# A change to a kernel

A Trainium2 kernel in Tile. Each change is traced through the code before it is run; then its result is given, and at the end why.

## The inputs

From the reference program:

~~~python
kernel_name = 'mk_prb_d1_jaxref_r4_a31bfd'
_drawn_inputs = setup_inputs
def setup_inputs(seed: int=0):
    np.random.seed(seed)
    _w = jnp.asarray
    def _L0_attn_setup():
        import jax, jax.numpy as jnp
        import numpy as np
        import math
        B, L, D_MODEL = (2, 512, 256)
        NUM_HEADS = 16
        FEATURE_DIM = 16
        HEAD_DIM = D_MODEL // NUM_HEADS
        EPS = 1e-12
        def taylor_exp(x):
            d = x.shape[-1]
            r2 = math.sqrt(2.0)
            rd = math.sqrt(d)
            rrd = math.sqrt(rd)
            x2 = (x[..., :, None] * x[..., None, :]).reshape(*x.shape[:-1], d * d) / r2
            ones = jnp.ones_like(x[..., :1])
            return jnp.concatenate([ones, x / rrd, x2 / rd], axis=-1)
        key = jax.random.key(seed)
        k0, k1, k2, k3, k4 = jax.random.split(key, 5)
        hidden_states = jax.random.normal(k0, (B, L, D_MODEL), dtype=jnp.float32)
        s = 1.0 / math.sqrt(D_MODEL)
        Wq = jax.random.normal(k1, (FEATURE_DIM * NUM_HEADS, D_MODEL), dtype=jnp.float32) * s
        Wk = jax.random.normal(k2, (FEATURE_DIM * NUM_HEADS, D_MODEL), dtype=jnp.float32) * s
        Wv = jax.random.normal(k3, (NUM_HEADS * HEAD_DIM, D_MODEL), dtype=jnp.float32) * s
        Wo = jax.random.normal(k4, (D_MODEL, NUM_HEADS * HEAD_DIM), dtype=jnp.float32) * s
        return {'hidden_states': hidden_states, 'Wq': Wq, 'Wk': Wk, 'Wv': Wv, 'Wo': Wo}
    _L0_attn_in = _L0_attn_setup()
    def _L0_ffn_setup():
        import jax, jax.numpy as jnp
        import numpy as np
        E = 8
        TOP_K = 2
        DIM = 256
        HID = 512
        key = jax.random.key(seed)
        k1, k2, k3, k4, k5 = jax.random.split(key, 5)
        s = 0.02
        x = jax.random.normal(k1, (2, 512, DIM), dtype=jnp.float32)
        Wg = jax.random.normal(k2, (DIM, E), dtype=jnp.float32) * s
        W1 = jax.random.normal(k3, (E, DIM, HID), dtype=jnp.float32) * s
        W2 = jax.random.normal(k4, (E, DIM, HID), dtype=jnp.float32) * s
        W3 = jax.random.normal(k5, (E, HID, DIM), dtype=jnp.float32) * s
        return {'x': x, 'Wg': Wg, 'W1': W1, 'W2': W2, 'W3': W3}
    _L0_ffn_in = _L0_ffn_setup()
    _d = {'L0_attn_hidden_states': _L0_attn_in['hidden_states'], 'L0_attn_Wq': _L0_attn_in['Wq'], 'L0_attn_Wk': _L0_attn_in['Wk'], 'L0_attn_Wv': _L0_attn_in['Wv'], 'L0_attn_Wo': _L0_attn_in['Wo'], 'L0_ffn_Wg': _L0_ffn_in['Wg'], 'L0_ffn_W1': _L0_ffn_in['W1'], 'L0_ffn_W2': _L0_ffn_in['W2'], 'L0_ffn_W3': _L0_ffn_in['W3']}
    _x0 = _d['L0_attn_hidden_states']
    _d['L0_attn_hidden_states'] = jax.random.normal(jax.random.fold_in(jax.random.key(seed), 1), (8, 512, 256), dtype=_x0.dtype)
    del _x0
    return _d
def setup_inputs(seed=0):
    import zlib
    import numpy as np
    out = dict(_drawn_inputs(seed))
    spreads = {}
    factors = {'L0_ffn_Wg': 3.884, 'L0_ffn_W1': 3.387, 'L0_ffn_W2': 3.356, 'L0_ffn_W3': 3.354}
    for name, (base, spread) in spreads.items():
        noise = np.random.default_rng([zlib.crc32(name.encode()), seed]).standard_normal(out[name].shape)
        drawn = base * np.exp(spread * noise) if base else spread * noise
        out[name] = jnp.asarray(drawn.astype(out[name].dtype))
    for name, factor in factors.items():
        out[name] = (out[name] * factor).astype(out[name].dtype)
    return out
~~~

## The kernel

This version passes the check below.

~~~python
from contextlib import ExitStack
import concourse.bass as bass
import concourse.tile as tile
from concourse import mybir
from concourse.masks import make_identity
from concourse._compat import with_exitstack
F32 = mybir.dt.float32
FR = mybir.dt.float32r
BF = mybir.dt.bfloat16
I32 = mybir.dt.int32
AF = mybir.ActivationFunctionType
ALU = mybir.AluOpType
AX = mybir.AxisListType
PSUM = bass.MemoryType.PSUM
B, L, D = 8, 512, 256
NH, HD = 16, 16
NT = B * L
NTILE = NT // 128
E, HID = 8, 512
GRP = 384
CAP = 3 * GRP
VW = NH * (HD + 1) + 16
EPS_LN = 1e-5
EPS_DEN = 1e-12
@with_exitstack
def kernel_body(
    ctx: ExitStack,
    tc: tile.TileContext,
    x: bass.AP,
    wqT: bass.AP,
    wkT: bass.AP,
    wvT: bass.AP,
    woT: bass.AP,
    wg: bass.AP,
    w1: bass.AP,
    w2: bass.AP,
    w3: bass.AP,
    out: bass.AP,
    cap: int = CAP,
):
    nc = tc.nc
    ngrp = cap // GRP
    nslot = E * cap
    nrows = nslot + 128
    xf = x.rearrange("b l c -> (b l) c")
    of = out.rearrange("b l c -> (b l) c")
    qd = tc.dram_tile([B, 2, 2, HD, 8, L], F32, name="qd")
    kd = tc.dram_tile([B, 2, HD, 2, 8, L], F32, name="kd")
    vd = tc.dram_tile([B, 128, 4, VW], F32, name="vd")
    yd = tc.dram_tile([B, 4, 128, L], F32, name="yd")
    zd = tc.dram_tile([B, NH, L], F32, name="zd")
    xa = tc.dram_tile([NT, D], F32, name="xa")
    xs = tc.dram_tile([nrows, D], F32, name="xs")
    ys = tc.dram_tile([nrows, D], F32, name="ys")
    wvd = tc.dram_tile([NT, E], F32, name="wvd")
    const = ctx.enter_context(tc.tile_pool(name="const", bufs=1))
    work = ctx.enter_context(ExitStack())
    att = work.enter_context(tc.tile_pool(name="att", bufs=2))
    ps = work.enter_context(tc.tile_pool(name="ps", bufs=2, space=PSUM))
    def ps_sc():
        return ps.tile([128, 512], F32, tag="sc", name="sc", bufs=4)
    def ps_av():
        return ps.tile([128, 512], F32, tag="av", name="av", bufs=2)
    def ps_ms():
        return ps.tile([128, 512], F32, tag="ms", name="ms", bufs=2)
    ident = const.tile([128, 128], F32, name="ident")
    make_identity(nc, ident)
    mask = const.tile([128, 128], F32, name="mask")
    nc.gpsimd.memset(mask, 1.0)
    nc.gpsimd.affine_select(
        mask, mask, pattern=[[1, 128]], compare_op=ALU.is_ge, fill=0.0, base=0, channel_multiplier=-1
    )
    trif = const.tile([128, 128], F32, name="trif")
    nc.vector.tensor_tensor(trif, mask, ident, ALU.subtract)
    tri = const.tile([128, 128], BF, name="tri")
    nc.vector.tensor_copy(tri, trif)
    ones = const.tile([128, 128], BF, name="ones")
    nc.gpsimd.memset(ones, 1.0)
    rowm = const.tile([128, 1], F32, name="rowm")
    nc.vector.tensor_reduce(rowm, ident[:, 16:128:32], AX.X, ALU.add)
    dcon = const.tile([128, B, 4], F32, name="dcon")
    for i in range(4):
        nc.gpsimd.memset(dcon[:, :, i : i + 1], 128.0 * i + 2.0 * EPS_DEN)
    nc.vector.tensor_scalar(dcon, dcon, rowm, None, ALU.mult)
    trash_i = const.tile([128, 1], I32, name="trash_i")
    nc.gpsimd.iota(trash_i, pattern=[[0, 1]], base=nslot, channel_multiplier=1)
    trash = const.tile([128, 1], F32, name="trash")
    nc.vector.tensor_copy(trash, trash_i)
    ew = const.tile([128, E], F32, name="ew")
    eoff = const.tile([128, E], F32, name="eoff")
    for e in range(E):
        nc.gpsimd.memset(ew[:, e : e + 1], float(E - e))
        nc.gpsimd.memset(eoff[:, e : e + 1], float(e * cap))
    zero = const.tile([128, 1024], F32, name="zero")
    nc.gpsimd.memset(zero, 0.0)
    z0 = 0
    while z0 < nrows:
        n = min(512, nrows - z0)
        nc.sync.dma_start(
            xs[z0 : z0 + n].rearrange("(p r) c -> p (r c)", p=128), zero[:, : n * 2]
        )
        z0 += n
    nc.sync.dma_start(ys[nslot:nrows], zero[:, :D])
    woh = const.tile([128, 2, D], FR, name="woh")
    wol = const.tile([128, 2, D], FR, name="wol")
    carry = const.tile([128, 4, B, 4], F32, name="carry")
    wsel = const.tile([128, NTILE, 2], F32, name="wsel")
    loc = const.tile([128, NTILE, 2], I32, name="loc")
    flag = const.tile([128, 1], I32, name="flag")
    def layernorm(pool, xt, xn, n):
        st = pool.tile([128, n, 6], F32, tag="st", name="st")
        mv = pool.tile([128, n, 2], F32, tag="mv", name="mv")
        for t in range(n):
            nc.vector.bn_stats(st[:, t, :], xt[:, t, :])
        for t in range(n):
            nc.vector.bn_aggr(mv[:, t, :], st[:, t, :])
        ve = pool.tile([128, n], F32, tag="ve", name="ve")
        nc.vector.tensor_scalar(ve, mv[:, :, 1], EPS_LN, None, ALU.add)
        sd = pool.tile([128, n], F32, tag="sd", name="sd")
        nc.scalar.activation(sd, ve, AF.Sqrt)
        r0 = pool.tile([128, n], F32, tag="r0", name="r0")
        nc.vector.reciprocal(r0, sd)
        t0 = pool.tile([128, n], F32, tag="t0", name="t0")
        nc.vector.tensor_tensor(t0, r0, r0, ALU.mult)
        nc.vector.tensor_tensor(t0, t0, ve, ALU.mult)
        nc.vector.tensor_scalar(t0, t0, -0.5, 1.5, ALU.mult, ALU.add)
        nc.vector.tensor_tensor(r0, r0, t0, ALU.mult)
        for t in range(n):
            nc.vector.tensor_scalar(
                xn[:, t, :], xt[:, t, :], mv[:, t, 0:1], r0[:, t : t + 1], ALU.subtract, ALU.mult
            )
    def split(hi, lo, src):
        nc.scalar.copy(hi, src)
        nc.vector.tensor_tensor(lo, src, hi.bitcast(F32), ALU.subtract)
    def mm3(acc, pairs):
        n = len(pairs)
        for i, (l, r) in enumerate(pairs):
            nc.tensor.matmul(acc, lhsT=l, rhs=r, start=i == 0, stop=i == n - 1)
    p0 = tc.tile_pool(name="p0", bufs=2)
    p0p = p0.__enter__()
    def load_split(src, rows, cols, hi, lo, name):
        raw = p0p.tile([128, rows, cols], F32, tag="wraw", name=name, bufs=2)
        nc.sync.dma_start(raw, src.rearrange("(k p) o -> p k o", p=128))
        nc.scalar.copy(hi, raw)
        nc.vector.tensor_tensor(lo, raw, hi.bitcast(F32), ALU.subtract)
        return raw
    wvg_h = p0p.tile([128, 2, D + E], FR, name="wvg_h", bufs=1)
    wvg_l = p0p.tile([128, 2, D + E], FR, name="wvg_l", bufs=1)
    wv_raw = load_split(wvT, 2, D, wvg_h[:, :, :D], wvg_l[:, :, :D], "wv_raw")
    wvp = p0p.tile([128, 2, 4, 128], F32, name="wvp", bufs=1)
    nc.gpsimd.memset(wvp, 0.0)
    for k in range(2):
        nc.gpsimd.tensor_copy(
            wvp[:, k].rearrange("p g (r s) -> p (g r) s", s=32)[:, :, :HD],
            wv_raw[:, k].rearrange("p (h d) -> p h d", d=HD),
        )
    load_split(wg, 2, E, wvg_h[:, :, D:], wvg_l[:, :, D:], "wg_raw")
    wqh = p0p.tile([128, 2, D], FR, name="wqh", bufs=1)
    wql = p0p.tile([128, 2, D], FR, name="wql", bufs=1)
    load_split(wqT, 2, D, wqh, wql, "wq_raw")
    wkh = p0p.tile([128, 2, D], FR, name="wkh", bufs=1)
    wkl = p0p.tile([128, 2, D], FR, name="wkl", bufs=1)
    load_split(wkT, 2, D, wkh, wkl, "wk_raw")
    load_split(woT, 2, D, woh, wol, "wo_raw")
    xn = p0p.tile([128, NTILE, D], F32, name="xn", bufs=1)
    lg = p0p.tile([128, NTILE, E], F32, name="lg", bufs=1)
    xsum = p0p.tile([128, 2, B, 4], F32, name="xsum", bufs=1)
    nc.gpsimd.memset(xsum, 0.0)
    for b in range(B):
        xt = p0p.tile([128, 4, D], F32, tag="xt", name="xt")
        nc.sync.dma_start(xt, x[b].rearrange("(t p) c -> p t c", p=128))
        layernorm(p0p, xt, xn[:, 4 * b : 4 * b + 4, :], 4)
        xh = p0p.tile([128, 2, L], FR, tag="xh", name="xh")
        xl = p0p.tile([128, 2, L], FR, tag="xl", name="xl")
        for k in range(2):
            pt = ps_sc()
            for t in range(4):
                nc.tensor.transpose(
                    pt[:, 128 * t : 128 * t + 128], xn[:, 4 * b + t, 128 * k : 128 * k + 128], ident
                )
            split(xh[:, k, :], xl[:, k, :], pt)
            nc.vector.tensor_reduce(
                xsum[:, k, b, 1:4], pt[:, : 3 * 128].rearrange("p (i n) -> p i n", n=128), AX.X, ALU.add
            )
        vst = p0p.tile([128, 4, VW], F32, tag="vst", name="vst")
        nc.gpsimd.memset(vst, 1.0)
        for t in range(4):
            pv = ps_ms()[:, : D + E]
            tk = slice(128 * t, 128 * t + 128)
            mm3(
                pv,
                [
                    (a[:, k, tk], w[:, k, :])
                    for k in range(2)
                    for a, w in ((xh, wvg_h), (xh, wvg_l), (xl, wvg_h))
                ],
            )
            nc.scalar.copy(
                vst[:, t, : NH * (HD + 1)].rearrange("p (h s) -> p h s", s=HD + 1)[:, :, :HD],
                pv[:, :D].rearrange("p (h d) -> p h d", d=HD),
            )
            nc.vector.tensor_copy(lg[:, 4 * b + t, :], pv[:, D:])
        nc.sync.dma_start(vd[b], vst)
        for wh, wl, dst, isq in ((wqh, wql, qd, True), (wkh, wkl, kd, False)):
            for j in range(2):
                pq = ps_sc()
                cs = slice(128 * j, 128 * j + 128)
                mm3(
                    pq,
                    [
                        (w[:, k, cs], a[:, k, :])
                        for k in range(2)
                        for w, a in ((wh, xh), (wh, xl), (wl, xh))
                    ],
                )
                qs = p0p.tile([128, 2, L], FR, tag="qs", name="qs", bufs=3)
                split(qs[:, 0, :], qs[:, 1, :], pq)
                if isq:
                    nc.sync.dma_start(dst[b, j].rearrange("a d p n -> (d p) a n"), qs.bitcast(F32))
                else:
                    for a in range(2):
                        nc.sync.dma_start(dst[b, j, :, a], qs[:, a, :].bitcast(F32))
    for i in range(2):
        nc.vector.tensor_tensor(
            xsum[:, :, :, i + 2], xsum[:, :, :, i + 2], xsum[:, :, :, i + 1], ALU.add
        )
    pc = ps_ms()
    for g in range(4):
        for k in range(2):
            nc.tensor.matmul(
                pc[:, 32 * g : 32 * g + 32],
                lhsT=wvp[:, k, g, :],
                rhs=xsum[:, k].rearrange("p b i -> p (b i)"),
                start=k == 0,
                stop=k == 1,
            )
    nc.vector.tensor_tensor(
        carry.rearrange("p g b i -> p g (b i)"),
        pc[:, :128].rearrange("p (g s) -> p g s", g=4),
        dcon.rearrange("p b i -> p (b i)").unsqueeze(1).to_broadcast([128, 4, 32]),
        ALU.add,
    )
    S3 = [128, NTILE, E]
    def rt(name, shape=S3, dt=F32):
        return p0p.tile(shape, dt, name=name, tag=name, bufs=1)
    def bc_e(t):
        return t.unsqueeze(2).to_broadcast(S3)
    def bc_t(t):
        return t.unsqueeze(1).to_broadcast(S3)
    tmp = rt("tmp")
    tmx = rt("tmx", [128, NTILE])
    v = [rt("v1", [128, NTILE]), rt("v2", [128, NTILE])]
    M = [rt("M1"), rt("M2")]
    lg2 = rt("lg2")
    for s in range(2):
        cur = lg if s == 0 else lg2
        nc.vector.tensor_reduce(v[s], cur, AX.X, ALU.max)
        nc.vector.tensor_tensor(tmp, cur, bc_e(v[s]), ALU.is_equal)
        nc.vector.tensor_tensor(tmp, tmp, bc_t(ew), ALU.mult)
        nc.vector.tensor_reduce(tmx, tmp, AX.X, ALU.max)
        nc.vector.tensor_tensor(M[s], tmp, bc_e(tmx), ALU.is_equal)
        if s == 0:
            nc.vector.scalar_tensor_tensor(lg2, M[0], -3.0e38, lg, ALU.mult, ALU.add)
    sel = rt("sel", S3, BF)
    nc.vector.tensor_tensor(sel, M[0], M[1], ALU.add)
    selr = sel.rearrange("p t e -> p (t e)")
    pr = ps_ms()
    nc.tensor.matmul(pr[:, : NTILE * E], lhsT=tri, rhs=selr, start=True, stop=True)
    pt_ = ps_ms()
    nc.tensor.matmul(pt_[:, : NTILE * E], lhsT=ones, rhs=selr, start=True, stop=True)
    sa = rt("sa")
    sb = rt("sb")
    nc.vector.memset(sa[:, 0:1, :], 0.0)
    nc.vector.tensor_copy(
        sa[:, 1:, :], pt_[:, : (NTILE - 1) * E].rearrange("p (t e) -> p t e", e=E)
    )
    tot = rt("tot", [128, E])
    cur, nxt = sa, sb
    d = 1
    while d < NTILE:
        nc.vector.tensor_copy(nxt[:, :d, :], cur[:, :d, :])
        nc.vector.tensor_tensor(nxt[:, d:, :], cur[:, d:, :], cur[:, : NTILE - d, :], ALU.add)
        cur, nxt = nxt, cur
        d *= 2
    nc.vector.tensor_tensor(
        tot, cur[:, NTILE - 1, :], pt_[:, (NTILE - 1) * E : NTILE * E], ALU.add
    )
    rank = rt("rank")
    nc.vector.tensor_tensor(
        rank, pr[:, : NTILE * E].rearrange("p (t e) -> p t e", e=E), cur, ALU.add
    )
    ovf = rt("ovf")
    nc.vector.tensor_scalar(ovf, rank, float(cap), None, ALU.is_ge)
    slot = rt("slot")
    nc.vector.tensor_tensor(slot, rank, bc_t(eoff), ALU.add)
    nc.vector.tensor_scalar(slot, slot, trash, None, ALU.subtract)
    novf = rt("novf")
    nc.vector.tensor_scalar(novf, ovf, -1.0, 1.0, ALU.mult, ALU.add)
    nc.vector.tensor_tensor(slot, slot, novf, ALU.mult)
    nc.vector.tensor_scalar(slot, slot, trash, None, ALU.add)
    locf = rt("locf", [128, NTILE, 2])
    for s in range(2):
        nc.vector.tensor_tensor(tmp, slot, M[s], ALU.mult)
        nc.vector.tensor_reduce(locf[:, :, s], tmp, AX.X, ALU.add)
    nc.vector.tensor_copy(loc, locf)
    ex = rt("ex", [128, NTILE])
    nc.vector.tensor_tensor(ex, v[1], v[0], ALU.subtract)
    nc.scalar.activation(ex, ex, AF.Exp)
    rd = rt("rd", [128, NTILE])
    nc.vector.tensor_scalar(rd, ex, 1.0, None, ALU.add)
    nc.vector.reciprocal(rd, rd)
    nc.vector.tensor_tensor(ex, ex, rd, ALU.mult)
    wk_ = [rd, ex]
    wov = rt("wov")
    for s in range(2):
        nc.vector.tensor_tensor(tmp, M[s], novf, ALU.mult)
        nc.vector.tensor_reduce(tmx, tmp, AX.X, ALU.add)
        nc.vector.tensor_tensor(wsel[:, :, s], tmx, wk_[s], ALU.mult)
    nc.vector.tensor_tensor(tmp, M[0], bc_e(wk_[0]), ALU.mult)
    nc.vector.tensor_tensor(wov, M[1], bc_e(wk_[1]), ALU.mult)
    nc.vector.tensor_tensor(wov, wov, tmp, ALU.add)
    nc.vector.tensor_tensor(wov, wov, ovf, ALU.mult)
    nc.sync.dma_start(wvd.rearrange("(t p) e -> p t e", p=128), wov)
    nc.vector.tensor_reduce(tmx[:, 0:1], tot, AX.X, ALU.max)
    nc.vector.tensor_scalar(tmx[:, 0:1], tmx[:, 0:1], float(cap), float(NTILE), ALU.is_gt, ALU.mult)
    nc.vector.tensor_copy(flag, tmx[:, 0:1])
    for t in range(NTILE):
        for s in range(2):
            ins = nc.gpsimd.indirect_dma_start(
                out=xs,
                out_offset=bass.IndirectOffsetOnAxis(ap=loc[:, t, s : s + 1], axis=0),
                in_=xn[:, t, :],
                in_offset=None,
            ).ins
            if t or s:
                tc.declare_no_dep(ins, group="dispatch", reason="slots are distinct")
            tc.add_to_no_dep_group("dispatch", ins)
    p0.__exit__(None, None, None)
    def attention(b):
        vt = att.tile([128, 4, VW], F32, tag="vt", name="vt")
        nc.sync.dma_start(vt, vd[b])
        for g in range(4):
            qt = att.tile([128, 2 * L], FR, tag="qt", name="qt", bufs=2)
            kt = att.tile([128, 2 * L], FR, tag="kt", name="kt", bufs=2)
            nc.sync.dma_start(
                qt.bitcast(F32),
                qd[b, :, :, :, 2 * g : 2 * g + 2, :]
                .rearrange("j a d p n -> (j a d) (p n)")
                .unsqueeze(1)
                .to_broadcast([64, 2, 2 * L]),
            )
            for j in range(2):
                for a in range(2):
                    o = 64 * j + 32 * a
                    nc.sync.dma_start(
                        kt[o : o + 32].bitcast(F32),
                        kd[b, j, :, :, 2 * g : 2 * g + 2, :].rearrange("d a p n -> (d a) (p n)"),
                    )
            pav = ps_av()
            for i in range(4):
                w = L - 128 * i
                n0 = min(128 * i, L - 256)
                A = att.tile([128, 4, w], F32, tag="A", name="A", bufs=4)
                for r in range(4):
                    p, j = r // 2, r % 2
                    o = 64 * j
                    psc = ps_sc()
                    nc.tensor.matmul(
                        psc[:, : L - n0],
                        lhsT=kt[o : o + 64, p * L + 128 * i : p * L + 128 * i + 128],
                        rhs=qt[o : o + 64, p * L + n0 : p * L + L],
                        start=True,
                        stop=True,
                    )
                    nc.scalar.activation(
                        A[:, r, :], psc[:, 128 * i - n0 : L - n0], AF.Square, bias=1.0, scale=0.25
                    )
                nc.vector.scalar_tensor_tensor(
                    A[:, :, :128],
                    A[:, :, :128],
                    1.0,
                    mask.unsqueeze(1).to_broadcast([128, 4, 128]),
                    ALU.add,
                    ALU.mult,
                )
                for r in range(4):
                    h = 4 * g + r
                    nc.tensor.matmul(
                        pav[32 * r : 32 * r + 32, 128 * i : L],
                        lhsT=vt[:, i, (HD + 1) * h : (HD + 1) * h + 32],
                        rhs=A[:, r, :],
                        start=i == 0,
                        stop=i == 3,
                    )
            av = att.tile([128, 4, 128], F32, tag="avs", name="avs")
            nc.vector.tensor_tensor(
                av,
                pav.rearrange("p (i n) -> p i n", n=128),
                carry[:, g, b, :].unsqueeze(2).to_broadcast([128, 4, 128]),
                ALU.add,
            )
            nc.sync.dma_start(yd[b, g], av.rearrange("p i n -> p (i n)"))
        den = att.tile([128, 64], F32, tag="den", name="den")
        yh4 = yd[b].rearrange("g (r s) n -> (g r) s n", s=32)
        nc.sync.dma_start(den, yh4[:, HD, :].rearrange("h (q n) -> h q n", n=64))
        nc.vector.reciprocal(den, den)
        nc.sync.dma_start(zd[b].rearrange("h (q n) -> (h q) n", n=64), den)
        yh = att.tile([128, 2, L], FR, tag="yh", name="yh", bufs=1)
        yl = att.tile([128, 2, L], FR, tag="yl", name="yl", bufs=1)
        for f in range(2):
            yn = att.tile([128, L], F32, tag="yn", name="yn")
            nc.sync.dma_start(yn, yh4[8 * f : 8 * f + 8, :HD, :])
            zn = att.tile([128, L], F32, tag="zn", name="zn")
            nc.sync.dma_start(
                zn, zd[b, 8 * f : 8 * f + 8, :].unsqueeze(1).to_broadcast([8, HD, L])
            )
            nc.gpsimd.tensor_tensor(yn, yn, zn, ALU.mult)
            split(yh[:, f, :], yl[:, f, :], yn)
        xr = att.tile([128, 4, D], F32, tag="xr", name="xr", bufs=1)
        nc.sync.dma_start(xr, x[b].rearrange("(t p) c -> p t c", p=128))
        for t in range(4):
            tk = slice(128 * t, 128 * t + 128)
            po = ps_ms()[:, :D]
            mm3(
                po,
                [
                    (a[:, f, tk], w[:, f, :])
                    for f in range(2)
                    for a, w in ((yh, woh), (yh, wol), (yl, woh))
                ],
            )
            nc.vector.tensor_tensor(xr[:, t, :], po, xr[:, t, :], ALU.add)
        nc.sync.dma_start(
            xa[L * b : L * b + L].rearrange("(t p) c -> p t c", p=128), xr
        )
    moe = work.enter_context(tc.tile_pool(name="moe", bufs=2))
    def weights(e):
        res = []
        for src, k, cols in ((w1[e], 2, HID), (w2[e], 2, HID), (w3[e], 4, D)):
            raw = moe.tile([128, 1024], F32, tag="raw", name="raw", bufs=2)
            nc.sync.dma_start(
                raw.rearrange("p (k o) -> p k o", k=k), src.rearrange("(k p) o -> p k o", p=128)
            )
            hi = moe.tile([128, 1024], FR, tag="whi", name="whi", bufs=5)
            lo = moe.tile([128, 1024], FR, tag="wlo", name="wlo", bufs=5)
            nc.vector.tensor_copy(hi, raw)
            nc.gpsimd.tensor_tensor(lo, raw, hi.bitcast(F32), ALU.subtract)
            res.append(
                (hi.rearrange("p (k o) -> p k o", k=k), lo.rearrange("p (k o) -> p k o", k=k))
            )
        return res
    def expert_group(e, gi, ws):
        (w1h, w1l), (w2h, w2l), (w3h, w3l) = ws
        base = e * cap + gi * GRP
        xr = moe.tile([128, 3, D], F32, tag="xsr", name="xsr")
        nc.sync.dma_start(xr, xs[base : base + GRP].rearrange("(t p) c -> p t c", p=128))
        xh = moe.tile([128, 2, GRP], FR, tag="xsh", name="xsh")
        xl = moe.tile([128, 2, GRP], FR, tag="xsl", name="xsl")
        for k in range(2):
            pt = ps_ms()
            for t in range(3):
                nc.tensor.transpose(
                    pt[:, 128 * t : 128 * t + 128], xr[:, t, 128 * k : 128 * k + 128], ident
                )
            split(xh[:, k, :], xl[:, k, :], pt[:, :GRP])
        ph = moe.tile([128, 4, GRP], FR, tag="ph", name="ph")
        pl = moe.tile([128, 4, GRP], FR, tag="pl", name="pl")
        for m in range(4):
            cs = slice(128 * m, 128 * m + 128)
            acc = []
            for wh, wl in ((w1h, w1l), (w2h, w2l)):
                pp = ps_sc()[:, :GRP]
                mm3(
                    pp,
                    [
                        (w[:, k, cs], a[:, k, :])
                        for k in range(2)
                        for w, a in ((wh, xh), (wh, xl), (wl, xh))
                    ],
                )
                acc.append(pp)
            sh = moe.tile([128, GRP], F32, tag="sh", name="sh")
            nc.scalar.activation(sh, acc[0], AF.Silu)
            nc.vector.tensor_tensor(sh, acc[1], sh, ALU.mult)
            nc.scalar.copy(ph[:, m, :], sh)
            nc.gpsimd.tensor_tensor(pl[:, m, :], sh, ph[:, m, :].bitcast(F32), ALU.subtract)
        yo = moe.tile([128, 3, D], F32, tag="yo", name="yo")
        for t in range(3):
            tk = slice(128 * t, 128 * t + 128)
            py = ps_ms()[:, :D]
            mm3(
                py,
                [
                    (a[:, m, tk], w[:, m, :])
                    for m in range(4)
                    for a, w in ((ph, w3h), (ph, w3l), (pl, w3h))
                ],
            )
            nc.scalar.copy(yo[:, t, :], py)
        nc.sync.dma_start(ys[base : base + GRP].rearrange("(t p) c -> p t c", p=128), yo)
    def combine(b):
        xr = moe.tile([128, 4, D], F32, tag="cx", name="cx")
        nc.sync.dma_start(xr, xa[L * b : L * b + L].rearrange("(t p) c -> p t c", p=128))
        for t in range(4):
            for s in range(2):
                yg = moe.tile([128, D], F32, tag="yg", name="yg", bufs=4)
                nc.gpsimd.indirect_dma_start(
                    out=yg,
                    out_offset=None,
                    in_=ys,
                    in_offset=bass.IndirectOffsetOnAxis(ap=loc[:, 4 * b + t, s : s + 1], axis=0),
                )
                nc.vector.scalar_tensor_tensor(
                    xr[:, t, :], yg, wsel[:, 4 * b + t, s : s + 1], xr[:, t, :], ALU.mult, ALU.add
                )
        nc.sync.dma_start(of[L * b : L * b + L].rearrange("(t p) c -> p t c", p=128), xr)
    for b in range(4):
        attention(b)
    for e in range(E):
        ws = weights(e)
        for gi in range(ngrp):
            expert_group(e, gi, ws)
        if e == 3:
            attention(4)
    for b in range(4):
        combine(b)
    for b in range(5, B):
        attention(b)
    for b in range(4, B):
        combine(b)
    work.close()
    op = ctx.enter_context(tc.tile_pool(name="op", bufs=2))
    ops = ctx.enter_context(tc.tile_pool(name="ops", bufs=2, space=PSUM))
    nt = nc.values_load(flag[0:1, 0:1], min_val=0, max_val=NTILE)
    with tc.For_i(0, nt, 1) as it:
        rows = bass.ds(it * 128, 128)
        xt = op.tile([128, 1, D], F32, name="oxt")
        nc.sync.dma_start(xt[:, 0, :], xf[rows, :])
        wo_ = op.tile([128, E], F32, name="owv")
        nc.sync.dma_start(wo_, wvd[rows, :])
        acc = op.tile([128, D], F32, name="oacc")
        nc.sync.dma_start(acc, of[rows, :])
        xo = op.tile([128, 1, D], F32, name="oxn")
        layernorm(op, xt, xo, 1)
        xT = op.tile([128, 2, 128], F32, name="oxT")
        pt = ops.tile([128, 2, 128], F32, tag="opt", name="opt")
        for k in range(2):
            nc.tensor.transpose(pt[:, k, :], xo[:, 0, 128 * k : 128 * k + 128], ident)
        nc.vector.tensor_copy(xT, pt)
        for e in range(E):
            wt = []
            for src, k, cols in ((w1[e], 2, HID), (w2[e], 2, HID), (w3[e], 4, D)):
                w = op.tile([128, k, cols], F32, tag=f"ow{len(wt)}", name="ow")
                nc.sync.dma_start(w, src.rearrange("(k p) o -> p k o", p=128))
                wt.append(w)
            po = op.tile([128, 4, 128], F32, tag="opo", name="opo")
            for m in range(4):
                pp = []
                for w in wt[:2]:
                    q = ops.tile([128, 128], F32, tag="oph", name="oph", bufs=4)
                    for k in range(2):
                        nc.tensor.matmul(
                            q,
                            lhsT=w[:, k, 128 * m : 128 * m + 128],
                            rhs=xT[:, k, :],
                            start=k == 0,
                            stop=k == 1,
                        )
                    pp.append(q)
                nc.scalar.activation(po[:, m, :], pp[0], AF.Silu)
                nc.vector.tensor_tensor(po[:, m, :], pp[1], po[:, m, :], ALU.mult)
            py = ops.tile([128, D], F32, tag="opy", name="opy")
            for m in range(4):
                nc.tensor.matmul(
                    py, lhsT=po[:, m, :], rhs=wt[2][:, m, :], start=m == 0, stop=m == 3
                )
            nc.vector.scalar_tensor_tensor(
                acc, py, wo_[:, e : e + 1], acc, ALU.mult, ALU.add
            )
        nc.sync.dma_start(of[rows, :], acc)
def kernel(**inputs):
    import numpy as np
    import concourse.bacc as bacc
    from concourse.bass_utils import run_bass_kernel_spmd
    a = {k: np.asarray(v) for k, v in inputs.items()}
    def heads(w):
        return w.T.reshape(D, 8, 2, HD).transpose(0, 2, 3, 1).reshape(D, D)
    data = {
        "x": a["L0_attn_hidden_states"],
        "wqT": heads(a["L0_attn_Wq"]),
        "wkT": heads(a["L0_attn_Wk"]),
        "wvT": a["L0_attn_Wv"].T,
        "woT": a["L0_attn_Wo"].T,
        "wg": a["L0_ffn_Wg"],
        "w1": a["L0_ffn_W1"],
        "w2": a["L0_ffn_W2"],
        "w3": a["L0_ffn_W3"],
    }
    nc = bacc.Bacc("TRN2", target_bir_lowering=False, num_devices=1)
    arrays, args = {}, []
    for name, arr in data.items():
        arr = np.ascontiguousarray(arr)
        arrays[f"in_{name}"] = arr
        args.append(
            nc.dram_tensor(f"in_{name}", arr.shape, mybir.dt.from_np(arr.dtype), kind="ExternalInput").ap()
        )
    o = nc.dram_tensor("out_0", (B, L, D), F32, kind="ExternalOutput").ap()
    with tile.TileContext(nc) as tc:
        kernel_body(tc, *args, o)
    r = run_bass_kernel_spmd(nc, [arrays], core_ids=[0])
    return r.results[0]["out_0"]
~~~

## The check

Each version is built for the chip and then run in the instruction-level simulator with its race detector on. The run must end, and the outputs must be finite and agree with the reference within bounds. A version can fail by a data race, a semaphore race, a deadlock, NaN or inf, wrong values, a read of memory that it has not written, or a refusal by the build. The simulator fills memory that was never written with NaN and refuses most reads of bytes that still belong to an earlier tile. Tile gives a tile its slot at its first write; tiles of one tag take their slots in the order in which the code first writes them, while other ready work may be reordered; a deadlock over slots is found when the kernel is built. The race detector takes semaphore waits and drains, with what follows from them, as order. Queue order serves between TensorE's matmuls and transposes, except in the row-tile case below; on another engine it does not order a compute instruction's write after an earlier compute instruction's read, whatever the distance. It also counts as data races, when nothing orders them, two engines on one PSUM bank and 32-partition quadrant, reads included; two matmuls from different row tiles of one tiling mode into one bank and quadrant; and two Pool instructions in which different Q7 cores both read or both write the same 16 partitions, the cores being counted from each operand's start partition. A wait on an engine's compute instruction covers its earlier compute instructions. Most reads of SBUF or PSUM bytes last written under another tensor's name are refused, padding included.

## Change 1, to the kernel above

~~~diff
--- before.py
+++ after.py
@@ -18,7 +18,7 @@
 NTILE = NT // 128
 E, HID = 8, 512
 GRP = 384
-CAP = 3 * GRP
+CAP = 2 * GRP
 VW = NH * (HD + 1) + 16
 EPS_LN = 1e-5
 EPS_DEN = 1e-12
@@ -42,6 +42,7 @@
     ngrp = cap // GRP
     nslot = E * cap
     nrows = nslot + 128
+    nxs = nslot + 2 * NT
     xf = x.rearrange("b l c -> (b l) c")
     of = out.rearrange("b l c -> (b l) c")
     qd = tc.dram_tile([B, 2, 2, HD, 8, L], F32, name="qd")
@@ -50,7 +51,7 @@
     yd = tc.dram_tile([B, 4, 128, L], F32, name="yd")
     zd = tc.dram_tile([B, NH, L], F32, name="zd")
     xa = tc.dram_tile([NT, D], F32, name="xa")
-    xs = tc.dram_tile([nrows, D], F32, name="xs")
+    xs = tc.dram_tile([nxs, D], F32, name="xs")
     ys = tc.dram_tile([nrows, D], F32, name="ys")
     wvd = tc.dram_tile([NT, E], F32, name="wvd")
     const = ctx.enter_context(tc.tile_pool(name="const", bufs=1))
@@ -86,6 +87,10 @@
     nc.gpsimd.iota(trash_i, pattern=[[0, 1]], base=nslot, channel_multiplier=1)
     trash = const.tile([128, 1], F32, name="trash")
     nc.vector.tensor_copy(trash, trash_i)
+    spread_i = const.tile([128, NTILE, 2], I32, name="spread_i")
+    nc.gpsimd.iota(spread_i, pattern=[[256, NTILE], [128, 2]], base=0, channel_multiplier=0)
+    spread = const.tile([128, NTILE, 2], F32, name="spread")
+    nc.vector.tensor_copy(spread, spread_i)
     ew = const.tile([128, E], F32, name="ew")
     eoff = const.tile([128, E], F32, name="eoff")
     for e in range(E):
@@ -94,8 +99,8 @@
     zero = const.tile([128, 1024], F32, name="zero")
     nc.gpsimd.memset(zero, 0.0)
     z0 = 0
-    while z0 < nrows:
-        n = min(512, nrows - z0)
+    while z0 < nslot:
+        n = min(512, nslot - z0)
         nc.sync.dma_start(
             xs[z0 : z0 + n].rearrange("(p r) c -> p (r c)", p=128), zero[:, : n * 2]
         )
@@ -106,6 +111,7 @@
     carry = const.tile([128, 4, B, 4], F32, name="carry")
     wsel = const.tile([128, NTILE, 2], F32, name="wsel")
     loc = const.tile([128, NTILE, 2], I32, name="loc")
+    locs = const.tile([128, NTILE, 2], I32, name="locs")
     flag = const.tile([128, 1], I32, name="flag")
     def layernorm(pool, xt, xn, n):
         st = pool.tile([128, n, 6], F32, tag="st", name="st")
@@ -303,6 +309,13 @@
         nc.vector.tensor_tensor(tmp, slot, M[s], ALU.mult)
         nc.vector.tensor_reduce(locf[:, :, s], tmp, AX.X, ALU.add)
     nc.vector.tensor_copy(loc, locf)
+    of_ = rt("of_", [128, NTILE, 2])
+    for s in range(2):
+        nc.vector.tensor_tensor(tmp, M[s], ovf, ALU.mult)
+        nc.vector.tensor_reduce(of_[:, :, s], tmp, AX.X, ALU.add)
+    nc.vector.tensor_tensor(of_, of_, spread, ALU.mult)
+    nc.vector.tensor_tensor(of_, of_, locf, ALU.add)
+    nc.vector.tensor_copy(locs, of_)
     ex = rt("ex", [128, NTILE])
     nc.vector.tensor_tensor(ex, v[1], v[0], ALU.subtract)
     nc.scalar.activation(ex, ex, AF.Exp)
@@ -328,7 +341,7 @@
         for s in range(2):
             ins = nc.gpsimd.indirect_dma_start(
                 out=xs,
-                out_offset=bass.IndirectOffsetOnAxis(ap=loc[:, t, s : s + 1], axis=0),
+                out_offset=bass.IndirectOffsetOnAxis(ap=locs[:, t, s : s + 1], axis=0),
                 in_=xn[:, t, :],
                 in_offset=None,
             ).ins
~~~

### Trace

1. The diff, hunk by hunk.
- `CAP = 2 * GRP`: `cap` 768, `ngrp` 2, `nslot` 6144, `nrows` 6272; touches `eoff`, `trash`, `ovf`, `flag`, `base` in `expert_group`.
- `nxs = nslot + 2 * NT` = 14336; DRAM tile `xs` becomes [14336, 256].
- New `const` tiles `spread_i` (I32, GpSimd `iota`) and `spread` (F32, VectorE copy), [128, 32, 2].
- The zero fill of `xs` stops at `nslot`.
- New `const` tile `locs`, I32 [128, 32, 2].
- New `p0` tile `of_`, seven VectorE instructions reusing `tmp`.
- The dispatch scatter takes `locs` in place of `loc`.

2. Does overflow now occur? 4096 tokens times 2 choices give 8192 assignments against 6144 slots, so at least 2048 overflow and some `tot` exceeds 768. Every partition holds the same `tot` (`lhsT=ones`), so `flag` = 32 and `tc.For_i(0, nt, 1)` runs 32 trips. With `cap` 1152 and a mean load of 1024 that loop may have run zero trips, so its body must be traced as new code.

3. Scatter indices. `pattern=[[256, NTILE], [128, 2]]` gives `spread` = 256t + 128s. An overflowing choice has `locf` = `trash` = 6144 + p, hence `locs` = 6144 + p + 256t + 128s. t=0, s=0: rows 6144..6271; s=1: 6272..6399; t=16, s=0: 10240..10367; t=31, s=1: 14208..14335, inside 14336. A fitting choice has `of_` = 0 and keeps e·768 + rank, below 6144, unique because rank counts earlier tokens of that expert. All values are exact in fp32. The Trainium skill, "DMA: Bandwidth & Descriptors", demands unique destination indices within one indirect scatter; p differs per row, which meets it, and across the 64 scatters the claim `reason="slots are distinct"` is true.

4. First writers. `spread_i` by `iota`, `spread` by the copy, `of_[:, :, s]` for both s by `tensor_reduce` before the multiply, `locs` whole by `tensor_copy(locs, of_)` before any scatter. `tmp` is one tile rewritten after its read by the `locf` reduce; Tile tracks that write-after-read. The `iota` has its own tile, starting at partition 0, so each Q7 core keeps its partitions against the neighbouring `memset(ew...)`. Growth: three times 256 bytes in `const`, 256 in `p0`; no sum formed.

5. Zero fill: z0 = 0, 512, ..., 5632, twelve DMAs with n = 512, source `zero[:, :1024]`. Rows 6144..14335 of `xs` stay partly unwritten. Who reads them? `expert_group` reads `xs[base : base + GRP]`, first base 0, last 7·768 + 384 = 5760, ending at 6144. The scatter is a plain write. Closed, provided an `out=xs` operand is not counted as a read. The exemption group holds only the scatters, so the dependences on the fill and of the `xsr` loads remain as drawn.

6. `combine` gathers `ys` by `loc`: overflowing choices read rows 6144 + p, written by `nc.sync.dma_start(ys[nslot:nrows], zero[:, :D])`, with `wsel` = 0 through `novf`. Rows 0..6143 are all written by the 16 groups. Zero times zero stays finite. Repeats are on the source side, which is allowed.

7. `weights(e)` with two groups: three `whi` and three `wlo` tiles per expert on 5 slots. Expert 1's third tile needs expert 0's `w1h` slot, released after the last group's matmuls, which need nothing from expert 1. No cycle arises from the shorter `gi` loop.

8. Overflow loop, values. `wov` = (M0·rd + M1·ex)·`ovf`; an unselected expert has M = 0, so weight 0 even where its rank exceeds 768. `wvd.rearrange("(t p) e -> p t e")` puts token 128t + p at row 128t + p, matching `rows = bass.ds(it * 128, 128)`: trip 0 rows 0..127, trip 16 rows 2048..2175, trip 31 rows 3968..4095. `layernorm(op, xt, xo, 1)` on `xf` repeats the `xn` that was dispatched. `q` = w[:, k, cs]ᵀ·xT is [hid, token]; `Silu` on `w1`, times `w2`; `py` = poᵀ·w3 is [token, D]; `acc` adds `py`·`wo_[:, e]`. This equals `expert_group` in plain fp32, and each assignment is counted either in `wsel` or in `wov`, never both.

9. Overflow loop, PSUM. `opt` 2 banks, `oph` 4, `opy` 2: 8, after `work.close()` frees `ps`. Two fp32 transposes share `pt` at disjoint columns without accumulation. Each `q` and `py` is its own tile with `start` on its first matmul. The Trainium skill, "PSUM — Partial Sum Buffer", forbids two engines on one bank and quadrant: ScalarE reads `pp[0]`, VectorE reads `pp[1]`, distinct live tiles. Each VectorE op has one PSUM input. Slots: m=0 takes two `oph`, m=1 the other two, m=2 reuses after the activation and multiply of m=0. The body is built whatever the trip count, so space and slot cycles were already settled.

10. Overflow loop, order. Could `acc` load `of[rows, :]` before `combine` stored it? The stores are traced accesses of the same tensor before the loop, and the register-based slice makes the dependence conservative; DMA completion is by semaphore, which Tile emits. Within a trip the store depends on the last `scalar_tensor_tensor`, which follows the load through `acc`. Trips touch disjoint rows, and the default back edge drains, barriers and resets semaphores. The `op` tiles reuse bytes of `att`; each (`oxt`, `owv`, `oacc`, `st`, `mv`, `ve`, `sd`, `r0`, `t0`, `oxn`, `oxT`, `ow`, `opo`) is written whole under its name before its first read, and `bn_stats` fills all 6 columns of `st`. The semaphore code at the back edge is not printed.

11. Run length: each trip issues 8·(16 + 4) matmuls, 2 transposes and 24 weight DMAs of 512 KiB; 32 trips add 5120 fp32 matmuls while the grouped path loses a third. The run ends; a time limit is not stated.

12. Weighing. No fault is certain on any schedule. The riskiest new access is the unordered scatter into the trash area, closed by `nc.vector.tensor_tensor(of_, of_, spread, ALU.mult)` with `nxs = nslot + 2 * NT`. Residual risks, in order: a race report on the indexed scatters or in the loop body now executed, then a refusal over the unwritten tail of `xs`. The forecast is a pass.

Verdict before the run: it passes the check (chance of passing: 77 in 100).

### Result

The version passed the check.

## Why change 1 passed

A near version failed with a data race:

~~~text
RaceCondition: Single-core race (core 0)
WRITE(xs_63) without proper synchronization with prior op WRITE(xs_63) that updates DMASW6_49 to 96, but this WRITE only waited on DMASW6_49 >= 80. Both are SDMA packets (numbered per (queue, engine) ring, over the whole run, in the order their producers registered them): prior is packet #46 on SWDGE queue 0 (qPoolDynamic) engine 3; current is packet #47 on SWDGE queue 0 (qPoolDynamic) engine 3: same ring (engine 3), but no packet from #46 up to (not including) #47 carries DMB or WB, and a bit on the later packet itself orders nothing before it. Remedy: DMB or WB on the earlier packet (or one  [cut]
[cut]
~~~

From that version to this one (the hunks that bear on the fault; one other is left out):

~~~diff
--- before.py
+++ after.py
@@ -43,4 +43,5 @@
     nslot = E * cap
     nrows = nslot + 128
+    nxs = nslot + 2 * NT
     xf = x.rearrange("b l c -> (b l) c")
     of = out.rearrange("b l c -> (b l) c")
@@ -51,5 +52,5 @@
     zd = tc.dram_tile([B, NH, L], F32, name="zd")
     xa = tc.dram_tile([NT, D], F32, name="xa")
-    xs = tc.dram_tile([nrows, D], F32, name="xs")
+    xs = tc.dram_tile([nxs, D], F32, name="xs")
     ys = tc.dram_tile([nrows, D], F32, name="ys")
     wvd = tc.dram_tile([NT, E], F32, name="wvd")
@@ -87,4 +88,8 @@
     trash = const.tile([128, 1], F32, name="trash")
     nc.vector.tensor_copy(trash, trash_i)
+    spread_i = const.tile([128, NTILE, 2], I32, name="spread_i")
+    nc.gpsimd.iota(spread_i, pattern=[[256, NTILE], [128, 2]], base=0, channel_multiplier=0)
+    spread = const.tile([128, NTILE, 2], F32, name="spread")
+    nc.vector.tensor_copy(spread, spread_i)
     ew = const.tile([128, E], F32, name="ew")
     eoff = const.tile([128, E], F32, name="eoff")
@@ -107,4 +112,5 @@
     wsel = const.tile([128, NTILE, 2], F32, name="wsel")
     loc = const.tile([128, NTILE, 2], I32, name="loc")
+    locs = const.tile([128, NTILE, 2], I32, name="locs")
     flag = const.tile([128, 1], I32, name="flag")
     def layernorm(pool, xt, xn, n):
@@ -304,4 +310,11 @@
         nc.vector.tensor_reduce(locf[:, :, s], tmp, AX.X, ALU.add)
     nc.vector.tensor_copy(loc, locf)
+    of_ = rt("of_", [128, NTILE, 2])
+    for s in range(2):
+        nc.vector.tensor_tensor(tmp, M[s], ovf, ALU.mult)
+        nc.vector.tensor_reduce(of_[:, :, s], tmp, AX.X, ALU.add)
+    nc.vector.tensor_tensor(of_, of_, spread, ALU.mult)
+    nc.vector.tensor_tensor(of_, of_, locf, ALU.add)
+    nc.vector.tensor_copy(locs, of_)
     ex = rt("ex", [128, NTILE])
     nc.vector.tensor_tensor(ex, v[1], v[0], ALU.subtract)
@@ -329,5 +342,5 @@
             ins = nc.gpsimd.indirect_dma_start(
                 out=xs,
-                out_offset=bass.IndirectOffsetOnAxis(ap=loc[:, t, s : s + 1], axis=0),
+                out_offset=bass.IndirectOffsetOnAxis(ap=locs[:, t, s : s + 1], axis=0),
                 in_=xn[:, t, :],
                 in_offset=None,
~~~

With `CAP = 2 * GRP`, 8192 choices meet 6144 slots, so at least 2048 overflow. The 64 scatters into `xs` drop their mutual ordering through `tc.declare_no_dep(ins, group="dispatch", reason="slots are distinct")`, which is sound only if no row is written twice.

The near version scattered by `loc`, which sends every overflow to row 6144 + p, so at least 2048 writes fall on 128 rows. The message names two `WRITE(xs_63)` on `qPoolDynamic`, where only the scatters write `xs`. Packet #47 waited for `DMASW6_49 >= 80`, one DMA short of the 96 of packet #46. The shared row is likely a trash row; the message does not name it.

The rule comes from the message, and the Trainium skill, "DMA: Bandwidth & Descriptors", agrees: one ring alone does not order two writes. The message names barrier bits on the earlier packet as a remedy; the skill gives the kernel author the completion semaphore.

Here `nc.vector.tensor_tensor(of_, of_, spread, ALU.mult)` and the following add give an overflowing choice `locs` = 6144 + p + 256t + 128s. That is unique per scatter and partition, at most 14335, and inside `nxs` = 14336.

The first kernel also scattered by `loc`. Its `cap` of 1152, against a mean load of 1024, likely left no colliding overflow. No instruction reads the trash rows of `xs`, so the near race is likely harmless on a chip (not run).

The trace in hindsight. Step 3 decided it, by testing `reason="slots are distinct"` with real row numbers.

Step 10 is false for `opo` in "written whole under its name before its first read". The multiply reads `po[:, 0, :]` with 1 of 4 slices written; each slice is written before its own read.

Step 5 guessed at the builder on the scope of the exemption group and on `out=xs` not counting as a read. Step 10 guessed on the conservative register slice, on `bn_stats` filling 6 columns and on the unprinted back-edge code.

The result settles three doubts in the simulator only: no race report on the scatters or the 32 trips, no refusal over the unwritten tail of `xs`, and a run that ends.

To carry over. When a capacity constant shrinks in a kernel whose scatters carry `declare_no_dep`, recount whether the overflow path now fires. Compute the destination rows across all exempted DMAs, dump rows included, to confirm that none repeats and the largest is in bounds.
